# A change to a kernel

A Trainium2 kernel in raw Bass. Each change is traced through the code before it is run; then its result is given, and at the end why.

## The inputs

From the reference program:

~~~python
kernel_name = 'mk_decoder_preln_d1_seqx_r8_e365d6'
~~~

The reference program's inputs, by name, type and shape:

~~~text
x: float32 [8, 128, 512]
ctx_4096: float32 [8, 128, 512]
L0_attn_Wq: float32 [512, 512]
L0_attn_Wk: float32 [128, 512]
L0_attn_Wv: float32 [128, 512]
L0_attn_Wo: float32 [512, 512]
L0_xattn_Wq: float32 [512, 4096]
L0_xattn_Wk: float32 [512, 512]
L0_xattn_Wv: float32 [512, 512]
L0_xattn_Wo: float32 [4096, 512]
L0_ffn_gate_w: float32 [512, 8]
L0_ffn_up_w: float32 [512, 1024]
L0_ffn_down_w: float32 [1024, 512]
L0_ffn_fc1_w: float32 [512, 256]
L0_ffn_fc2_w: float32 [256, 512]
L0_ffn_expert_w: float32 [256, 256]
L0_ffn_ln_gamma: float32 [512]
L0_ffn_ln_beta: float32 [512]
~~~

## The kernel

This version passes the check below. Parts that the changes do not touch are left out, as marked.

~~~python
from contextlib import ExitStack
import numpy as np
import concourse.bass as bass
from concourse import mybir
F32 = mybir.dt.float32
F32R = mybir.dt.float32r
ALU = mybir.AluOpType
ACT = mybir.ActivationFunctionType
AX = mybir.AxisListType
P = 128
NB = 8
D = 512
KC = D // P
EPS = 1e-5
SH, SKV, SD = 32, 8, 16
SG = SH // SKV
S_SCALE = 1.0 / float(np.sqrt(SD))
MASKED = -float(2.0 ** 126)
XH, XKV, XD = 32, 4, 128
XG = XH // XKV
KEYS = 2 * P
X_SCALE = 1.0 / float(np.sqrt(XD))
DUOS = NB * XG // 2
PB = XG // 2
INT, LAT, NE = 1024, 256, 8
IC, LC = INT // P, LAT // P
KB = 1024
def decoder_layer(nc, x, ctx, s_wq, s_wk, s_wv, s_wo, x_wq, x_wk, x_wv, x_wo, gate_w, up_w, down_w,
                  fc1_w, fc2_w, expert_w, gamma, beta, rope, out):
    with ExitStack() as stack:
        def sem(name):
            return stack.enter_context(nc.semaphore(name))
        at, cursor = {}, 16512
        for region, size in (("X", 16 * KB), ("XT", 32 * KB), ("WQ", 32 * KB), ("WO", 32 * KB),
                             ("Q", 32 * KB), ("O", 16 * KB), ("KV", 12 * KB), ("P", 8 * KB),
                             ("PT", 8 * KB), ("ST", 8 * KB), ("F", 9 * KB + 512), ("C", 2 * KB)):
            at[region] = cursor
            cursor += size
        def sb(name, region, kb, shape, dt=F32):
            return nc.alloc_sbuf_tensor_at(name, [P, *shape], dt, offset=at[region] + int(kb * KB))
        def f32(ap):
            return ap.bitcast(F32)
# ... lines 43 to 52 left out
        top8 = sb("top8", "C", 1.5625, [2, NE])
        route = sb("route", "C", 1.6875, [2])
        mv1 = sb("mv1", "C", 1.71875, [2])
        rstd1 = sb("rstd1", "C", 1.8125, [1])
        var1 = sb("var1", "C", 1.84375, [1])
        stats1 = sb("stats1", "C", 1.875, [6])
        XTh = sb("XTh", "XT", 0, [KC, NB * P], F32R)
        XTl = sb("XTl", "XT", 16, [KC, NB * P], F32R)
        SQh = sb("SQh", "WO", 0, [KC, D], F32R)
        SQl = sb("SQl", "WO", 8, [KC, D], F32R)
        SOh = sb("SOh", "WO", 16, [SG, D], F32R)
        SOl = sb("SOl", "WO", 24, [SG, D], F32R)
        XKh = sb("XKh", "Q", 0, [KC, D], F32R)
        XKl = sb("XKl", "Q", 8, [KC, D], F32R)
        XVh = sb("XVh", "Q", 16, [KC, D], F32R)
        XVl = sb("XVl", "Q", 24, [KC, D], F32R)
        SKVh = sb("SKVh", "KV", 0, [KC, 2 * P], F32R)
        SKVl = sb("SKVl", "KV", 4, [KC, 2 * P], F32R)
        xnTh = sb("xnTh", "KV", 8, [KC, P], F32R)
        xnTl = sb("xnTl", "KV", 10, [KC, P], F32R)
        KVst = sb("KVst", "O", 0, [XKV, 1024], F32R)
        Kbdh = sb("Kbdh", "WQ", 0, [KC, D], F32R)
        QTh = sb("QTh", "WQ", 8, [KC, P], F32R)
        KTh = sb("KTh", "WQ", 10, [KC, P], F32R)
        HTh = sb("HTh", "WQ", 12, [KC, KEYS], F32R)
        Kbdl = sb("Kbdl", "WQ", 16, [KC, D], F32R)
        QTl = sb("QTl", "WQ", 24, [KC, P], F32R)
        KTl = sb("KTl", "WQ", 26, [KC, P], F32R)
        HTl = sb("HTl", "WQ", 28, [KC, KEYS], F32R)
        Pa = sb("Pa", "P", 0, [3, D])
        cx = sb("cx", "P", 6, [D])
        PTah = sb("PTah", "PT", 0, [2, D], F32R)
        PTal = sb("PTal", "PT", 4, [2, D], F32R)
        xn = sb("xn", "ST", 0, [D])
        xn2 = sb("xn2", "ST", 2, [D])
        kr = sb("kr", "ST", 4, [D])
        mask_r = sb("mask_r", "ST", 6.5, [P], F32R)
        a_max = sb("a_max", "ST", 7, [SH])
        a_nb = sb("a_nb", "ST", 7.125, [SH])
        a_sum = sb("a_sum", "ST", 7.25, [SH])
        a_rec = sb("a_rec", "ST", 7.375, [SH])
        mask_f = sb("mask_f", "ST", 7.5, [P])
        VBW = P + SD
        Vbdh = sb("Vbdh", "F", 0, [SKV * VBW], F32R)
        Vbdl = sb("Vbdl", "F", 4.5, [SKV * VBW], F32R)
        OTh, OTl = PTah[:, 0, :], PTal[:, 0, :]
        temp_h = sb("temp_h", "XT", 0, [KC, NB * P])
        temp_l = sb("temp_l", "XT", 16, [KC, NB * P])
        last2, last1 = slice((NB - 2) * P, (NB - 1) * P), slice((NB - 1) * P, NB * P)
        rope_q1, rope_q2, q_rot = temp_h[:, :, last1], temp_l[:, :, last1], temp_l[:, :, last2]
        rope_k1, rope_k2 = temp_h[:, 0, last2], temp_h[:, 1, last2]
        q_first = sb("q_first", "PT", 0, [KC, P])
        rawQ = sb("rawQ", "O", 0, [KC, D])
        rawO = sb("rawO", "O", 8, [KC, D])
        rawOg = sb("rawOg", "XT", 0, [KC, D])
        rawKV = sb("rawKV", "P", 0, [2, D])
        rawXK = sb("rawXK", "XT", 8, [KC, D])
        rawXV = sb("rawXV", "XT", 16, [KC, D])
        WQh = sb("WQh", "WQ", 0, [XG, KC, P], F32R)
        WQl = sb("WQl", "WQ", 16, [XG, KC, P], F32R)
        WOh = sb("WOh", "WO", 0, [XG, D], F32R)
        WOl = sb("WOl", "WO", 16, [XG, D], F32R)
        Qh = sb("Qh", "Q", 0, [2, XG, KEYS], F32R)
        Ql = sb("Ql", "Q", 16, [2, XG, KEYS], F32R)
        Oh = sb("Oh", "O", 0, [2, XG, P], F32R)
        Ol = sb("Ol", "O", 8, [2, XG, P], F32R)
        KV = sb("KV", "KV", 0, [3, 1024], F32R)
        Pb = sb("Pb", "P", 0, [4, 2, KEYS])
        PTh = sb("PTh", "PT", 0, [2, D], F32R)
        PTl = sb("PTl", "PT", 4, [2, D], F32R)
        raw = sb("raw", "ST", 0, [4, D])
        raw_first = sb("raw_first", "WO", 0, [XG, D])
        b_max = sb("b_max", "F", 8, [4, 2])
        b_nb = sb("b_nb", "F", 8.0625, [4, 2])
        b_sum = sb("b_sum", "F", 8.125, [4, 2])
        b_rec = sb("b_rec", "F", 8.1875, [4, 2])
        UPh = sb("UPh", "WQ", 0, [KC, INT], F32R)
        UPl = sb("UPl", "WQ", 16, [KC, INT], F32R)
        DNh = sb("DNh", "XT", 0, [IC, D], F32R)
        DNl = sb("DNl", "XT", 16, [IC, D], F32R)
        F1h = sb("F1h", "Q", 0, [KC, LAT], F32R)
        F2h = sb("F2h", "Q", 4, [LC, D], F32R)
        HBh = sb("HBh", "Q", 8, [IC, KEYS], F32R)
        F1l = sb("F1l", "Q", 16, [KC, LAT], F32R)
        F2l = sb("F2l", "Q", 20, [LC, D], F32R)
        HBl = sb("HBl", "Q", 24, [IC, KEYS], F32R)
        EXh = sb("EXh", "KV", 8, [LC, LAT], F32R)
        EXl = sb("EXl", "KV", 10, [LC, LAT], F32R)
        xn3 = sb("xn3", "F", 0, [2, D])
        GTh = sb("GTh", "F", 4, [KC, P], F32R)
        GTl = sb("GTl", "F", 6, [KC, P], F32R)
        gate_raw = sb("gate_raw", "F", 8.5, [KC, NE])
        X3h = sb("X3h", "KV", 0, [KC, KEYS], F32R)
        X3l = sb("X3l", "KV", 4, [KC, KEYS], F32R)
        gam = sb("gam", "WO", 0, [D])
        bet = sb("bet", "WO", 2, [D])
        ysh = sb("ysh", "WO", 12, [2, D])
        yy = sb("yy", "WO", 16, [2, D])
        yo = sb("yo", "WO", 20, [2, D])
        xb = sb("xb", "WO", 24, [2, D])
        lgT = sb("lgT", "WO", 28, [KEYS])
        logits = sb("logits", "WO", 29.25, [2, NE])
        hr = sb("hr", "O", 0, [2, D])
        hq = sb("hq", "O", 4, [2, D])
        LTh = sb("LTh", "O", 8, [LC, KEYS], F32R)
        LTl = sb("LTl", "O", 10, [LC, KEYS], F32R)
        ETh = sb("ETh", "O", 12, [LC, KEYS], F32R)
        ETl = sb("ETl", "O", 14, [LC, KEYS], F32R)
        kv_scratch = nc.dram_tensor("kv_scratch", (XKV, NB, P, 1024), F32, kind="Internal").ap()
        bank = [stack.enter_context(nc.psum_tensor(f"bank{i}", [P, 512], F32)) for i in range(8)]
        def split3(pe, dst, lh, ll, rh, rl, start, stop):
            pe.matmul(dst, lh, rh, start=start, stop=False)
            pe.matmul(dst, lh, rl, start=False, stop=False)
            return pe.matmul(dst, ll, rh, start=False, stop=stop)
        ld_x0, ld_x, ld_q, ld_kv, ld_o, ld_xk, ld_xv, ld_rope, ld_cx, st_kv, st_xt = (sem(n) for n in (
            "ld_x0", "ld_x", "ld_q", "ld_kv", "ld_o", "ld_xk", "ld_xv", "ld_rope", "ld_cx", "st_kv", "st_xt"))
        g_const, g_rstd1, g_rstd, g_kbd, g_norm, g_xw = (sem(n) for n in (
            "g_const", "g_rstd1", "g_rstd", "g_kbd", "g_norm", "g_xw"))
        pe_w, pe_xn, pe_ht, pe_qkv, pe_kvp, pe_qk, pe_s, pe_pt, pe_pv, pe_wo = (sem(n) for n in (
            "pe_w", "pe_xn", "pe_ht", "pe_qkv", "pe_kvp", "pe_qk", "pe_s", "pe_pt", "pe_pv", "pe_wo"))
        a_w, a_xn, a_ht, a_v, a_kvp, a_qk, a_exp, a_pt, a_o = (sem(n) for n in (
            "a_w", "a_xn", "a_ht", "a_v", "a_kvp", "a_qk", "a_exp", "a_pt", "a_o"))
        a_wog, a_xw, v_xw = sem("a_wog"), sem("a_xw"), sem("v_xw")
        v_c, v_w, v_st, v_xn, v_xnl, v_htl, v_rt, v_qr, v_vl, v_kvl, v_qkl, v_kbd, v_mx, v_nb, \
            v_rec, v_ptl, v_ol, v_x2, v_st2, v_xn2 = (sem(n) for n in (
                "v_c", "v_w", "v_st", "v_xn", "v_xnl", "v_htl", "v_rt", "v_qr", "v_vl", "v_kvl",
                "v_qkl", "v_kbd", "v_mx", "v_nb", "v_rec", "v_ptl", "v_ol", "v_x2", "v_st2", "v_xn2"))
        b_ld_first = sem("b_ld_first")
        b_ld = [sem(f"b_ld{i}") for i in range(4)]
        b_kv = [sem(f"b_kv{i}") for i in range(3)]
        b_pe_q, b_pe_s, b_pe_pt, b_pe_pv, b_pe_wo = (sem(n) for n in (
            "b_pe_q", "b_pe_s", "b_pe_pt", "b_pe_pv", "b_pe_wo"))
        b_a_w, b_a_q, b_a_exp, b_a_pt, b_a_o = (sem(n) for n in (
            "b_a_w", "b_a_q", "b_a_exp", "b_a_pt", "b_a_o"))
        b_v_mx, b_v_nb, b_v_rec, b_v_pt, b_v_q, b_v_o, b_v_x = (sem(n) for n in (
            "b_v_mx", "b_v_nb", "b_v_rec", "b_v_pt", "b_v_q", "b_v_o", "b_v_x"))
        b_g_w, b_g_norm = sem("b_g_w"), sem("b_g_norm")
        ld_gate, c_ld, c_out = sem("ld_gate"), sem("c_ld"), [sem("c_out0"), sem("c_out1")]
        c_pe_x, c_pe_g, c_pe_gt, c_pe_h, c_pe_l, c_pe_e, c_pe_y = (sem(n) for n in (
            "c_pe_x", "c_pe_g", "c_pe_gt", "c_pe_h", "c_pe_l", "c_pe_e", "c_pe_y"))
        c_a_x, c_a_g, c_a_hr, c_a_h, c_a_l, c_a_y = (sem(n) for n in (
            "c_a_x", "c_a_g", "c_a_hr", "c_a_h", "c_a_l", "c_a_y"))
        c_v_g0, c_v_st, c_v_xn, c_v_x, c_v_h2, c_v_h, c_v_l, c_v_r, c_v_y, c_v_n = (
            sem(n) for n in ("c_v_g0", "c_v_st", "c_v_xn", "c_v_x", "c_v_h2", "c_v_h", "c_v_l",
                             "c_v_r", "c_v_y", "c_v_n"))
        c_g_r, c_g_xb = sem("c_g_r"), sem("c_g_xb")
        W0 = XG
        WPG = 2 * XG
        ffn_chunks = (
            [(up_w[kc * P:(kc + 1) * P, n * D:(n + 1) * D], UPh[:, kc, n * D:(n + 1) * D],
              UPl[:, kc, n * D:(n + 1) * D]) for kc in range(KC) for n in range(INT // D)]
            + [(fc1_w[c * 2 * P:(c + 1) * 2 * P, :].rearrange("(k p) n -> p k n", p=P),
                F1h[:, 2 * c:2 * c + 2, :], F1l[:, 2 * c:2 * c + 2, :]) for c in range(KC // 2)]
            + [(fc2_w[c * P:(c + 1) * P, :], F2h[:, c, :], F2l[:, c, :]) for c in range(LC)]
            + [(down_w[c * P:(c + 1) * P, :], DNh[:, c, :], DNl[:, c, :]) for c in range(IC)]
            + [(expert_w.rearrange("(k p) n -> p k n", p=P), EXh[:, :, :], EXl[:, :, :])])
        NUP = KC * INT // D
        NFC = KC // 2 + LC
        NF = len(ffn_chunks)
        def wq_src(g, h):
            return x_wq.rearrange("(k p) (h n) -> h p k n", p=P, n=XD)[XG * g + h]
        def wo_src(g, h):
            return x_wo.rearrange("(h p) n -> h p n", p=XD)[XG * g + h]
        def chunk_steps(last):
            steps = [((0, 0, 1, 2, 3, 4, 5, 5)[h], "wo", h) for h in range(XG)]
            if not last:
                steps += [(17 + h, "wq", h) for h in range(XG)]
            else:
                steps += [(17 + i, "ffn", i) for i in range(NUP)]
                steps += [(24 + (i - NUP) // 2, "ffn", i) for i in range(NUP, NUP + NFC)]
                steps += [(26 + (i - NUP - NFC) * 2 // 3, "ffn", i) for i in range(NUP + NFC, NF)]
            return steps
        def raw_view(slot, dst):
            v = raw[:, slot, :]
            if len(dst.shape) == 3:
                v = v.rearrange("p (k n) -> p k n", k=dst.shape[1])
            return v
        def targets(kind, i):
            if kind == "wo":
                return WOh[:, i, :], WOl[:, i, :]
            if kind == "wq":
                return WQh[:, i, :, :], WQl[:, i, :, :]
            return ffn_chunks[i][1:]
        WBANK = (2, 3, 4, 5, 6, 7, 4, 5, 6, 7)
        QBANK = (2, 3, 5, 4)
        LN3_STEPS = (22, 24)
        VBANK = (4, 1)
        block = stack.enter_context(nc.Block())
        @block.sync
        def _(sp):
            sp.dma_start(x_res[:, 0, :], x[0]).then_inc(ld_x0, 16)
            sp.dma_start(rope_t[:], rope).then_inc(ld_rope, 16)
            sp.dma_start(rawQ[:], s_wq.rearrange("(m p) n -> p m n", p=P)).then_inc(ld_q, 16)
            sp.dma_start(rawKV[:, 0, :], s_wk).then_inc(ld_kv, 16)
            sp.dma_start(rawKV[:, 1, :], s_wv).then_inc(ld_kv, 16)
            sp.dma_start(rawO[:], s_wo.rearrange("(m p) n -> p m n", p=P)).then_inc(ld_o, 16)
            sp.dma_start(rawXK[:], x_wk.rearrange("(k p) n -> p k n", p=P)).then_inc(ld_xk, 16)
            sp.dma_start(rawXV[:], x_wv.rearrange("(k p) n -> p k n", p=P)).then_inc(ld_xv, 16)
            sp.dma_start(x_res[:, 1:, :], x[1:].rearrange("b t d -> t b d")).then_inc(ld_x, 16)
            sp.dma_start(cx[:], ctx[0]).then_inc(ld_cx, 16)
            sp.sem_inc(st_xt, 32)
            sp.sem_inc(st_kv, 16)
            def keep(b):
                sp.wait_ge(v_htl, 2 * b + 2)
                for src, dst in ((HTh, XTh), (HTl, XTl)):
                    sp.dma_start(f32(dst[:].rearrange("p k (b n) -> p b k n", b=NB)[:, b]),
                                 f32(src[:, :, P:KEYS])).then_inc(st_xt, 16)
            def store_kv(b):
                sp.wait_ge(v_kvl, 4 * b + 8)
                sp.dma_start(kv_scratch[:, b].rearrange("g p n -> p g n"), f32(KVst[:])).then_inc(st_kv, 16)
            with sp.Fori(0, NB - 1) as b:
                next_ctx = sp.snap(b + 1)
                sp.wait_ge(pe_ht, 2 * b + 1)
                sp.dma_start(cx[:], ctx[next_ctx]).then_inc(ld_cx, 16)
                keep(b)
                store_kv(b)
            sp.wait_ge(pe_qkv, 2 * NB)
            for h in range(XG):
                sp.dma_start(raw_first[:, h, :].rearrange("p (k n) -> p k n", k=KC), wq_src(0, h)).then_inc(b_ld_first, 16)
            sp.wait_ge(st_kv, 16 * NB)
            for b in range(3):
                sp.dma_start(f32(KV[:, b, :]), kv_scratch[0, b]).then_inc(b_kv[b], 16)
            keep(NB - 1)
            sp.wait_ge(pe_pv, NB)
            sp.dma_start(gate_raw[:], gate_w.rearrange("(k p) n -> p k n", p=P)).then_inc(ld_gate, 16)
            store_kv(NB - 1)
            sp.wait_ge(st_kv, 16 * NB + 16)
            sp.wait_ge(pe_ht, 2 * NB)
            def first_loads(g):
                for n in range(4):
                    src = wo_src(g, n)
                    sp.wait_ge(b_g_w, W0 + WPG * g + n - 3)
                    sp.dma_start(raw[:, n, :], src).then_inc(b_ld[n], 16)
# ... lines 286 to 323 left out
        def _(gp):
# ... lines 325 to 333 left out
            def inv_std1(b):
                gp.wait_ge(v_st, b + 1)
                gp.tensor_tensor(rstd1[:], var1[:], half[:], ALU.pow).then_inc(g_rstd1, 1)
# ... lines 337 to 345 left out
            def diagonal_keys(b, ms):
                for m in ms:
                    gp.wait_ge(a_qk, 2 * b + 2)
                    src = f32(KTh[:, m, :]).unsqueeze(1).to_broadcast([P, SG, P])
                    gp.tensor_tensor(Kbdh[:, m, :].rearrange("p (c k) -> p c k", c=SG), src,
                                     bd_mask[:].unsqueeze(2).to_broadcast([P, SG, P]), ALU.mult).then_inc(g_kbd, 1)
            def lo_part(src, count, dst, hi):
                gp.wait_ge(b_a_w, count)
                gp.tensor_tensor(dst, src, f32(hi), ALU.subtract).then_inc(b_g_w, 1)
            def first_wq_lo(h):
                lo_part(raw_first[:, h, :].rearrange("p (k n) -> p k n", k=KC), h + 1, WQl[:, h, :, :], WQh[:, h, :, :])
            def batch(b, last):
                for j in range(SKV):
# ... lines 359 to 362 left out
                    gp.tensor_tensor(pj, pj, a_rec[:, SG * j:SG * j + SG].unsqueeze(2).to_broadcast([P, SG, P]),
                                     ALU.mult).then_inc(g_norm, 1)
                if not last:
                    diagonal_keys(b + 1, (0, 1))
# ... lines 367 to 380 left out
            def norm(g, k):
                gp.wait_ge(b_v_rec, DUOS * g + k + 1)
                pk = Pb[:, k % 4, :, :]
                gp.tensor_tensor(pk, pk, b_rec[:, k % 4, :].unsqueeze(2).to_broadcast([P, 2, KEYS]),
                                 ALU.mult).then_inc(b_g_norm, 1)
            def inv_std(n):
                gp.wait_ge(c_v_st, n)
                gp.tensor_tensor(rstd[:], var_eps[:], half[:], ALU.pow).then_inc(c_g_r, 1)
# ... lines 389 to 408 left out
            def pair(c, last):
                for t in range(2):
                    gp.wait_ge(c_ld, 32)
                    gp.wait_ge(c_v_n, 6 * c + 6)
                    gp.tensor_tensor(xb[:, t, :], x_res[:, 2 * c + t, :], bet[:], ALU.add).then_inc(c_g_xb, 1)
                for t in range(2 if last else 4):
                    inv_std(4 * c + t + 3)
# ... lines 416 to 419 left out
        def _(pe):
# ... lines 421 to 431 left out
            def turn_xn(b):
                pe.wait_ge(v_xn, b + 1)
                for kc in range(KC):
                    op = pe.transpose(bank[0][:, kc * P:(kc + 1) * P], xn[:, kc * P:(kc + 1) * P], ident[:])
                op.then_inc(pe_xn, 1)
            def q_product(kcs):
                for kc in kcs:
                    op = split3(pe, bank[1][:], xnTh[:, kc, :], xnTl[:, kc, :], SQh[:, kc, :], SQl[:, kc, :],
                                kc == 0, kc == KC - 1)
                if KC - 1 in kcs:
                    op.then_inc(pe_qkv, 1)
            def kv_product(kcs):
                for kc in kcs:
                    op = split3(pe, bank[0][:, 0:2 * P], xnTh[:, kc, :], xnTl[:, kc, :], SKVh[:, kc, :],
                                SKVl[:, kc, :], kc == 0, kc == KC - 1)
                if KC - 1 in kcs:
                    op.then_inc(pe_qkv, 1)
            def turn_qk(b, q):
                pe.wait_ge(v_qr, 2 * b + 2)
                for m in range(KC):
                    op = pe.transpose(bank[2][:, m * P:(m + 1) * P], q[:, m, :], ident[:])
                op.then_inc(pe_qk, 1)
                for m in range(KC):
                    op = pe.transpose(bank[3][:, m * P:(m + 1) * P], kr[:, m * P:(m + 1) * P], ident[:])
                op.then_inc(pe_qk, 1)
            def turn_context(b):
                pe.wait_ge(ld_cx, 16 * b + 16)
                for kc in range(KC):
                    op = pe.transpose(bank[1][:, kc * P:(kc + 1) * P], cx[:, kc * P:(kc + 1) * P], ident[:])
                op.then_inc(pe_ht, 1)
            def cross_values(t, kcs):
                for kc in kcs:
                    op = split3(pe, bank[VBANK[t]][:], HTh[:, kc, t * P:(t + 1) * P], HTl[:, kc, t * P:(t + 1) * P],
                                XVh[:, kc, :], XVl[:, kc, :], kc == 0, kc == KC - 1)
                if KC - 1 in kcs:
                    op.then_inc(pe_kvp, 1)
            def cross_keys(n):
                for gg in range(2):
                    g = 2 * n + gg
                    dst = bank[6 + n][:, gg * KEYS:(gg + 1) * KEYS]
                    for kc in range(KC):
                        op = split3(pe, dst, XKh[:, kc, g * XD:(g + 1) * XD], XKl[:, kc, g * XD:(g + 1) * XD],
                                    HTh[:, kc, :], HTl[:, kc, :], kc == 0, kc == KC - 1)
                op.then_inc(pe_kvp, 1)
# ... lines 476 to 489 left out
            def queries(g_count, head, pair, bk):
                pe.wait_ge(b_g_w, g_count)
                for kc in range(KC):
                    op = split3(pe, bank[bk][:, (head % 2) * KEYS:(head % 2 + 1) * KEYS],
                                WQh[:, head, kc, :], WQl[:, head, kc, :],
                                XTh[:, kc, pair * KEYS:(pair + 1) * KEYS], XTl[:, kc, pair * KEYS:(pair + 1) * KEYS],
                                kc == 0, kc == KC - 1)
                op.then_inc(b_pe_q, 1)
# ... lines 498 to 508 left out
                def values(j):
                    pe.wait_ge(v_ptl, SKV * b + j + 1)
                    if j == 0:
                        pe.wait_ge(v_vl, b + 1)
                        pe.wait_ge(a_v, b + 1)
                    op = split3(pe, bank[7][:], Vbdh[:, j * P:(j + 1) * P], Vbdl[:, j * P:(j + 1) * P],
                                PTah[:, j % 2, :], PTal[:, j % 2, :], j == 0, j == SKV - 1)
                    if j == SKV - 1:
                        op.then_inc(pe_pv, 1)
# ... lines 518 to 614 left out
            def out_piece(g, b, i):
                pe.wait_ge(b_v_o, DUOS * g + PB * b + i + 2)
                pe.wait_ge(b_g_w, W0 + WPG * g + 2 * i + 2)
                if i == 0:
                    pe.wait_ge(b_v_x, NB * g + b + 1)
                for h in range(2):
                    head = 2 * i + h
                    op = split3(pe, bank[7][:], Oh[:, b % 2, head, :], Ol[:, b % 2, head, :], WOh[:, head, :],
                                WOl[:, head, :], head == 0, head == XG - 1)
                op.then_inc(b_pe_wo, 1)
            def turn_x3(c):
                for t in range(2):
                    pe.wait_ge(c_v_xn, 2 * c + t + 1)
                    for kc in range(KC):
                        op = pe.transpose(bank[2 + t][:, kc * P:(kc + 1) * P], xn3[:, t, kc * P:(kc + 1) * P],
                                          ident[:])
                    op.then_inc(c_pe_x, 1)
# ... lines 632 to 686 left out
            def pair(c, last):
                pe.wait_ge(c_v_x, 2 * c + 2)
                pe.wait_ge(c_v_y, 2 * c + 1)
                for kc in range(KC):
                    op = split3(pe, bank[0][:, 0:KEYS], GTh[:, kc, :], GTl[:, kc, :], X3h[:, kc, :], X3l[:, kc, :],
                                kc == 0, kc == KC - 1)
                op.then_inc(c_pe_g, 1)
                pe.wait_ge(c_v_y, 2 * c + 2)
                for m in range(LC):
                    for kc in range(KC):
                        op = split3(pe, bank[1][:, m * KEYS:(m + 1) * KEYS], F1h[:, kc, m * P:(m + 1) * P],
                                    F1l[:, kc, m * P:(m + 1) * P], X3h[:, kc, :], X3l[:, kc, :], kc == 0, kc == KC - 1)
                op.then_inc(c_pe_l, 1)
                for n in range(IC // 2):
                    for mm in range(2):
                        m = 2 * n + mm
                        for kc in range(KC):
                            op = split3(pe, bank[2 + n][:, mm * KEYS:(mm + 1) * KEYS], UPh[:, kc, m * P:(m + 1) * P],
                                        UPl[:, kc, m * P:(m + 1) * P], X3h[:, kc, :], X3l[:, kc, :],
                                        kc == 0, kc == KC - 1)
                    op.then_inc(c_pe_h, 1)
                    if n == 0:
                        pe.wait_ge(c_a_g, c + 2)
                        for t in range(2):
                            op = pe.transpose(bank[0][:, KEYS + t * P:KEYS + (t + 1) * P],
                                              lgT[:, t * P:(t + 1) * P], ident[:])
                        op.then_inc(c_pe_gt, 1)
                    if n == 1:
                        pe.wait_ge(b_g_w, W0 + WPG * (XKV - 1) + XG + NF)
                        pe.wait_ge(c_v_l, 2 * c + 1)
                        for m in range(LC):
                            for kc in range(LC):
                                op = split3(pe, bank[1][:, m * KEYS:(m + 1) * KEYS], EXh[:, kc, m * P:(m + 1) * P],
                                            EXl[:, kc, m * P:(m + 1) * P], LTh[:, kc, :], LTl[:, kc, :],
                                            kc == 0, kc == LC - 1)
                        op.then_inc(c_pe_e, 1)
                pe.wait_ge(c_v_l, 2 * c + 2)
                pe.wait_ge(c_v_r, c + 1)
                for t in range(2):
                    for kc in range(LC):
                        op = split3(pe, bank[t][:], ETh[:, kc, t * P:(t + 1) * P], ETl[:, kc, t * P:(t + 1) * P],
                                    F2h[:, kc, :], F2l[:, kc, :], kc == 0, kc == LC - 1)
                    op.then_inc(c_pe_y, 1)
                if not last:
                    pe.wait_ge(c_v_h, 4 * c + 2)
                    turn_x3(c + 1)
                pe.wait_ge(b_v_x, NB * XKV + 1)
                for t in range(2):
                    for m in range(IC):
                        if t == 0 and m % 2 == 0:
                            pe.wait_ge(c_v_h, 4 * c + m // 2 + 1)
                        op = split3(pe, bank[6 + t][:], HBh[:, m, t * P:(t + 1) * P], HBl[:, m, t * P:(t + 1) * P],
                                    DNh[:, m, :], DNl[:, m, :], m == 0, m == IC - 1)
                    op.then_inc(c_pe_y, 1)
            with pe.Fori(0, NB // 2 - 1) as c:
                pair(c, False)
            pair(NB // 2 - 1, True)
        @block.scalar
        def _(act):
            def hi(dst, src):
                return act.activation(dst, src, ACT.Copy)
            def weight_a(n):
                act.wait_ge(pe_w, n + 1)
                if n < 4:
                    dst = SQh[:, n, :]
                elif n < 6:
                    dst = SKVh[:, 2 * (n - 4):2 * (n - 4) + 2, :].rearrange("p k n -> p (k n)")
                else:
                    dst = SOh[:, n - 6, :]
                hi(dst, bank[WBANK[n]][:]).then_inc(a_w, 1)
            def xn_hi(b):
                act.wait_ge(pe_xn, b + 1)
                hi(xnTh[:], bank[0][:].rearrange("p (k n) -> p k n", k=KC)).then_inc(a_xn, 1)
            def values_hi(b):
                act.wait_ge(pe_qkv, 2 * b + 2)
                hi(Vbdh[:].rearrange("p (j c) -> p j c", c=VBW)[:, :, 0:SD],
                   bank[0][:, P:2 * P].rearrange("p (j d) -> p j d", j=SKV)).then_inc(a_v, 1)
            def qk_hi(b):
                act.wait_ge(pe_qk, 2 * b + 1)
                hi(QTh[:], bank[2][:].rearrange("p (k n) -> p k n", k=KC)).then_inc(a_qk, 1)
                act.wait_ge(pe_qk, 2 * b + 2)
                hi(KTh[:], bank[3][:].rearrange("p (k n) -> p k n", k=KC)).then_inc(a_qk, 1)
            def context_hi(b):
                act.wait_ge(pe_ht, 2 * b + 1)
                hi(HTh[:, :, 0:P], bank[1][:].rearrange("p (k n) -> p k n", k=KC)).then_inc(a_ht, 1)
            def latents_hi(b):
                act.wait_ge(pe_ht, 2 * b + 2)
                act.wait_ge(st_xt, 32 * b + 32)
                hi(HTh[:, :, P:KEYS], bank[0][:].rearrange("p (k n) -> p k n", k=KC)).then_inc(a_ht, 1)
            def cross_values_hi(b, t):
                act.wait_ge(pe_kvp, 4 * b + 3 * t + 1)
                hi(KVst[:, :, 2 * KEYS + t * P:2 * KEYS + (t + 1) * P],
                   bank[VBANK[t]][:].rearrange("p (g n) -> p g n", g=XKV)).then_inc(a_kvp, 1)
            def cross_keys_hi(b, n):
                act.wait_ge(pe_kvp, 4 * b + n + 2)
                hi(KVst[:, 2 * n:2 * n + 2, 0:KEYS],
                   bank[6 + n][:].rearrange("p (g n) -> p g n", g=2)).then_inc(a_kvp, 1)
            def probs(b, j):
                act.wait_ge(v_nb, SKV * b + j + 1)
                if j >= 3:
                    act.wait_ge(pe_pt, SKV * b + j - 2)
                for c in range(SG):
                    h = SG * j + c
                    op = act.activation(Pa[:, j % 3, c * P:(c + 1) * P], bank[2 + j % 3][:, c * P:(c + 1) * P],
                                        ACT.Exp, bias=a_nb[:, h:h + 1], scale=S_SCALE, accum_out=a_sum[:, h:h + 1])
                op.then_inc(a_exp, 1)
            def first_wq(h):
                act.wait_ge(b_ld_first, 16 * XG)
                hi(WQh[:, h, :, :], raw_first[:, h, :].rearrange("p (k n) -> p k n", k=KC)).then_inc(b_a_w, 1)
# ... lines 796 to 839 left out
            act.wait_ge(v_c, 2)
            values_hi(0)
            act.wait_ge(ld_xv, 16)
            hi(XVh[:], rawXV[:]).then_inc(a_xw, 1)
            for j in range(3):
                probs(0, j)
            with act.Fori(0, NB - 1) as b:
                batch(b, False)
            batch(NB - 1, True)
            def weight(slot, loads, hi_dst):
                act.wait_ge(b_ld[slot], 16 * loads)
                hi(hi_dst, raw_view(slot, hi_dst)).then_inc(b_a_w, 1)
            def probs_b(g, k):
                act.wait_ge(b_v_nb, DUOS * g + k + 1)
                for h in range(2):
                    op = act.activation(Pb[:, k % 4, h, :], bank[k % 3][:, h * KEYS:(h + 1) * KEYS], ACT.Exp,
                                        bias=b_nb[:, k % 4, h:h + 1], scale=X_SCALE,
                                        accum_out=b_sum[:, k % 4, h:h + 1])
                op.then_inc(b_a_exp, 1)
            def queries(count, fill, parity, bk=6):
                act.wait_ge(b_pe_q, 2 * count)
                hi(Qh[:, parity, 2 * fill:2 * fill + 2, :],
                   bank[bk][:].rearrange("p (h n) -> p h n", h=2)).then_inc(b_a_q, 1)
            act.wait_ge(pe_kvp, 4 * NB)
            act.wait_ge(st_xt, 32 * NB + 32)
            for h in range(6, XG):
                first_wq(h)
            for f in range(4):
                queries(f + 1, f, 0, QBANK[f])
            probs_b(0, 0)
            probs_b(0, 1)
            act.wait_ge(b_g_w, W0)
            act.wait_ge(ld_gate, 16)
            act.wait_ge(c_v_g0, 2)
            hi(GTh[:, :, 0:NE], gate_raw[:]).then_inc(c_a_g, 1)
            def outputs(g, k):
                act.wait_ge(b_pe_pv, DUOS * g + k + 1)
                b, i = k // PB, k % PB
                hi(Oh[:, b % 2, 2 * i:2 * i + 2, :],
                   bank[5][:, 0:KEYS].rearrange("p (h n) -> p h n", h=2)).then_inc(b_a_o, 1)
            def group(g, last):
                chunks = chunk_steps(last)
                for k in range(DUOS):
                    act.wait_ge(b_pe_pt, DUOS * g + k + 1)
                    hi(PTh[:, k % 2, :], bank[3 + k % 2][:]).then_inc(b_a_pt, 1)
                    if k + 2 < DUOS:
                        probs_b(g, k + 2)
                    elif not last:
                        probs_b(g + 1, k + 2 - DUOS)
                    for n, (step, kind, i) in enumerate(chunks):
                        if step == k:
                            if kind == "wo":
                                act.wait_ge(b_pe_wo, PB * NB * g + 1)
                            elif kind == "wq" or i < NUP:
                                act.wait_ge(b_pe_q, XG + DUOS * g + 17 + i)
                            elif i < NUP + NFC:
                                act.wait_ge(b_pe_s, DUOS * g + 24)
                            elif i < NF - 1:
                                act.wait_ge(b_pe_q, XG + DUOS * g + 24)
                            else:
                                act.wait_ge(b_pe_pv, DUOS * g + 24)
                            weight(n % 4, 4 * g + n // 4 + 1, targets(kind, i)[0])
                    if k % 2 == 1 and (k < DUOS - XG or not last):
                        queries(4 + 16 * g + k // 2 + 1, (k % XG) // 2, (k // XG + 1) % 2)
                    if k:
                        outputs(g, k - 1)
                outputs(g, DUOS - 1)
            with act.Fori(0, XKV - 1) as g:
                group(g, False)
            group(XKV - 1, True)
            def x3_hi(c):
                for t in range(2):
                    act.wait_ge(c_pe_x, 2 * c + t + 1)
                    hi(X3h[:, :, t * P:(t + 1) * P],
                       bank[2 + t][:].rearrange("p (k n) -> p k n", k=KC)).then_inc(c_a_x, 1)
            def pair(c, last):
                act.wait_ge(c_pe_g, c + 1)
                hi(lgT[:], bank[0][:, 0:KEYS]).then_inc(c_a_g, 1)
                act.wait_ge(c_pe_l, c + 1)
                hi(LTh[:].rearrange("p m n -> p (m n)"), bank[1][:]).then_inc(c_a_l, 1)
                for n in range(IC // 2):
                    act.wait_ge(c_pe_h, 4 * c + n + 1)
                    act.activation(hr[:, n % 2, :], bank[2 + n][:], ACT.Relu).then_inc(c_a_hr, 1)
                    if n == 2:
                        act.wait_ge(c_pe_e, c + 1)
                        hi(ETh[:].rearrange("p m n -> p (m n)"), bank[1][:]).then_inc(c_a_l, 1)
                    act.wait_ge(c_v_h2, 4 * c + n + 1)
                    hi(HBh[:, 2 * n:2 * n + 2, :].rearrange("p m n -> p (m n)"), hq[:, n % 2, :]).then_inc(c_a_h, 1)
                if not last:
                    x3_hi(c + 1)
                for t in range(2):
                    act.wait_ge(c_pe_y, 4 * c + 3 + t)
                    hi(ysh[:, t, :], bank[6 + t][:]).then_inc(c_a_y, 1)
            x3_hi(0)
            with act.Fori(0, NB // 2 - 1) as c:
                pair(c, False)
            pair(NB // 2 - 1, True)
        @block.vector
        def _(dve):
            def lo(dst, src, hi_part):
                return dve.tensor_tensor(dst, src, f32(hi_part), ALU.subtract)
            dve.memset(f32(Vbdh[:]), 0.0).then_inc(v_c, 1)
            dve.memset(f32(Vbdl[:]), 0.0).then_inc(v_c, 1)
            dve.wait_ge(g_const, 6)
            dve.tensor_copy(ident_r[:], ident[:]).then_inc(v_c, 1)
            dve.tensor_copy(mask_r[:], mask_f[:]).then_inc(v_c, 1)
            def ln1_stats(b):
                dve.drain()
                dve.bn_stats(stats1[:], x_res[:, b, :])
                dve.drain()
                dve.bn_aggr(mv1[:], stats1[:])
                dve.drain()
                dve.tensor_scalar(var1[:], mv1[:, 1:2], EPS, None, ALU.add).then_inc(v_st, 1)
            def weight_a(n):
                dve.wait_ge(a_w, n + 1)
                if n < 4:
                    dst, h = SQl[:, n, :], SQh[:, n, :]
                elif n < 6:
                    dst = SKVl[:, 2 * (n - 4):2 * (n - 4) + 2, :].rearrange("p k n -> p (k n)")
                    h = SKVh[:, 2 * (n - 4):2 * (n - 4) + 2, :].rearrange("p k n -> p (k n)")
                else:
                    dst, h = SOl[:, n - 6, :], SOh[:, n - 6, :]
                lo(dst, bank[WBANK[n]][:], h).then_inc(v_w, 1)
            def norm_stats(src, sem_st):
                dve.drain()
                dve.bn_stats(stats[:], src)
                dve.drain()
                dve.bn_aggr(mv[:], stats[:])
                dve.drain()
                dve.tensor_scalar(var_eps[:], mv[:, 1:2], EPS, None, ALU.add).then_inc(sem_st, 1)
            cosf, sinf = rope_t[:, 0:SD], rope_t[:, SD:2 * SD]
            HD = SD // 2
            def ln1(b):
                dve.wait_ge(g_rstd1, b + 1)
                dve.tensor_scalar(xn[:], x_res[:, b, :], mv1[:, 0:1], rstd1[:], ALU.subtract,
                                  ALU.mult).then_inc(v_xn, 1)
            def ln1_lo(b):
                dve.wait_ge(a_xn, b + 1)
                lo(xnTl[:], bank[0][:].rearrange("p (k n) -> p k n", k=KC), xnTh[:]).then_inc(v_xnl, 1)
            def rotate(src, t1, t2, m, nh):
                s4, a4, b4 = (t.rearrange("p (m h d) -> p m h d", m=m, d=SD) if len(t.shape) == 2 else
                              t.rearrange("p m (h d) -> p m h d", d=SD) for t in (src, t1, t2))
                cos4 = cosf.unsqueeze(1).unsqueeze(1).to_broadcast([P, m, nh, SD])
                sin4 = [sinf[:, n * HD:(n + 1) * HD].unsqueeze(1).unsqueeze(1).to_broadcast([P, m, nh, HD])
                        for n in range(2)]
                dve.tensor_tensor(a4, s4, cos4, ALU.mult).then_inc(v_rt, 1)
                dve.tensor_tensor(b4[:, :, :, 0:HD], s4[:, :, :, HD:SD], sin4[0], ALU.mult).then_inc(v_rt, 1)
                dve.tensor_tensor(b4[:, :, :, HD:SD], s4[:, :, :, 0:HD], sin4[1], ALU.mult).then_inc(v_rt, 1)
            def rope_q(b, t1, t2, q):
                dve.wait_ge(pe_qkv, 2 * b + 1)
                rotate(bank[1][:], t1, t2, KC, SH // KC)
                dve.wait_ge(v_rt, 6 * b + 3)
                dve.tensor_tensor(q, t1, t2, ALU.add).then_inc(v_qr, 1)
            def rope_k(b, t1, t2):
                dve.wait_ge(pe_qkv, 2 * b + 2)
                rotate(bank[0][:, 0:P], t1, t2, 1, SKV)
                dve.wait_ge(v_rt, 6 * b + 6)
                k1, k2 = (t.rearrange("p (j d) -> p j d", d=SD).unsqueeze(2).to_broadcast([P, SKV, SG, SD])
                          for t in (t1, t2))
                dve.tensor_tensor(kr[:].rearrange("p (j g d) -> p j g d", j=SKV, g=SG), k1, k2,
                                  ALU.add).then_inc(v_qr, 1)
            def values_lo(b):
                dve.wait_ge(a_v, b + 1)
                vv = [t[:].rearrange("p (j c) -> p j c", c=VBW)[:, :, 0:SD] for t in (Vbdl, Vbdh)]
                lo(vv[0], bank[0][:, P:2 * P].rearrange("p (j d) -> p j d", j=SKV), vv[1]).then_inc(v_vl, 1)
            def qk_lo(b):
                dve.wait_ge(a_qk, 2 * b + 1)
                lo(QTl[:], bank[2][:].rearrange("p (k n) -> p k n", k=KC), QTh[:]).then_inc(v_qkl, 1)
                dve.wait_ge(a_qk, 2 * b + 2)
                lo(KTl[:], bank[3][:].rearrange("p (k n) -> p k n", k=KC), KTh[:]).then_inc(v_qkl, 1)
            def diagonal_keys(b, ms):
                dve.wait_ge(v_qkl, 2 * b + 2)
                for m in ms:
                    dve.tensor_tensor(Kbdl[:, m, :].rearrange("p (c k) -> p c k", c=SG),
                                      f32(KTl[:, m, :]).unsqueeze(1).to_broadcast([P, SG, P]),
                                      bd_mask[:].unsqueeze(2).to_broadcast([P, SG, P]), ALU.mult).then_inc(v_kbd, 1)
            def latents(b, t):
                dve.wait_ge(a_ht, 2 * b + t + 1)
                src = bank[1 - t][:].rearrange("p (k n) -> p k n", k=KC)
                cols = slice(t * P, (t + 1) * P)
                lo(HTl[:, :, cols], src, HTh[:, :, cols]).then_inc(v_htl, 1)
            def cross_values_lo(b, t):
                dve.wait_ge(a_kvp, 4 * b + 3 * t + 1)
                lo(KVst[:, :, 3 * KEYS + t * P:3 * KEYS + (t + 1) * P],
                   bank[VBANK[t]][:].rearrange("p (g n) -> p g n", g=XKV),
                   KVst[:, :, 2 * KEYS + t * P:2 * KEYS + (t + 1) * P]).then_inc(v_kvl, 1)
            def cross_keys_lo(b, n):
                dve.wait_ge(a_kvp, 4 * b + n + 2)
                lo(KVst[:, 2 * n:2 * n + 2, KEYS:2 * KEYS], bank[6 + n][:].rearrange("p (g n) -> p g n", g=2),
                   KVst[:, 2 * n:2 * n + 2, 0:KEYS]).then_inc(v_kvl, 1)
            def maxima(b, j):
                dve.wait_ge(pe_s, SKV * b + j + 1)
                hs = slice(SG * j, SG * j + SG)
                dve.tensor_reduce(a_max[:, hs], bank[2 + j % 3][:].rearrange("p (c k) -> p c k", c=SG), AX.X,
                                  ALU.max).then_inc(v_mx, 1)
                dve.wait_ge(v_mx, SKV * b + j + 1)
                dve.tensor_scalar(a_nb[:, hs], a_max[:, hs], -S_SCALE, None, ALU.mult).then_inc(v_nb, 1)
            def reciprocals_a(b, j):
                dve.wait_ge(a_exp, SKV * b + j + 1)
                hs = slice(SG * j, SG * j + SG)
                dve.reciprocal(a_rec[:, hs], a_sum[:, hs]).then_inc(v_rec, 1)
            def batch(b, last, stats_ahead):
# ... lines 1042 to 1066 left out
                dve.wait_ge(pe_wo, b + 1)
                dve.tensor_tensor(x_res[:, b, :], x_res[:, b, :], bank[7][:], ALU.add).then_inc(v_x2, 1)
                norm_stats(x_res[:, b, :], v_st2)
                dve.wait_ge(g_rstd, b + 1)
                dve.tensor_scalar(xn2[:], x_res[:, b, :], mv[:, 0:1], rstd[:], ALU.subtract,
                                  ALU.mult).then_inc(v_xn2, 1)
                cross_values_lo(b, 0)
                latents(b, 1)
# ... lines 1075 to 1119 left out
            def maxima_b(g, k):
                dve.wait_ge(b_pe_s, DUOS * g + k + 1)
                dve.tensor_reduce(b_max[:, k % 4, :], bank[k % 3][:].rearrange("p (h k) -> p h k", h=2), AX.X,
                                  ALU.max).then_inc(b_v_mx, 1)
                dve.wait_ge(b_v_mx, DUOS * g + k + 1)
                dve.tensor_scalar(b_nb[:, k % 4, :], b_max[:, k % 4, :], -X_SCALE, None, ALU.mult).then_inc(b_v_nb, 1)
            def reciprocals(g, k):
                dve.wait_ge(b_a_exp, DUOS * g + k + 1)
                dve.reciprocal(b_rec[:, k % 4, :], b_sum[:, k % 4, :]).then_inc(b_v_rec, 1)
            def queries(count, fill, parity, bk=6):
                dve.wait_ge(b_a_q, count)
                lo(Ql[:, parity, 2 * fill:2 * fill + 2, :], bank[bk][:].rearrange("p (h n) -> p h n", h=2),
                   Qh[:, parity, 2 * fill:2 * fill + 2, :]).then_inc(b_v_q, 1)
            def residual(g, b):
                dve.wait_ge(b_pe_wo, PB * NB * g + PB * b + PB + 1)
                dve.tensor_tensor(x_res[:, b, :], x_res[:, b, :], bank[7][:], ALU.add).then_inc(b_v_x, 1)
            dve.memset(f32(GTh[:]), 0.0).then_inc(c_v_g0, 1)
            dve.memset(f32(GTl[:]), 0.0).then_inc(c_v_g0, 1)
            dve.wait_ge(c_v_g0, 2)
            dve.sem_inc(b_v_pt, 2)
            dve.sem_inc(b_v_o, 1)
            dve.sem_inc(b_v_x, 1)
            def ln3(c, t, n):
                dve.wait_ge(c_g_r, n)
                dve.tensor_scalar(xn3[:, t, :], x_res[:, 2 * c + t, :], mv[:, 0:1], rstd[:], ALU.subtract,
                                  ALU.mult).then_inc(c_v_xn, 1)
            def x3_lo(c):
                for t in range(2):
                    dve.wait_ge(c_a_x, 2 * c + t + 1)
                    lo(X3l[:, :, t * P:(t + 1) * P], bank[2 + t][:].rearrange("p (k n) -> p k n", k=KC),
                       X3h[:, :, t * P:(t + 1) * P]).then_inc(c_v_x, 1)
            for f in range(4):
                queries(f + 1, f, 0, QBANK[f])
            for k in range(2):
                maxima_b(0, k)
            for k in range(2):
                reciprocals(0, k)
            dve.wait_ge(c_a_g, 1)
            lo(GTl[:, :, 0:NE], gate_raw[:], GTh[:, :, 0:NE]).then_inc(c_v_g0, 1)
            def outputs(g, k):
                dve.wait_ge(b_a_o, DUOS * g + k + 1)
                b, i = k // PB, k % PB
                lo(Ol[:, b % 2, 2 * i:2 * i + 2, :], bank[5][:, 0:KEYS].rearrange("p (h n) -> p h n", h=2),
                   Oh[:, b % 2, 2 * i:2 * i + 2, :]).then_inc(b_v_o, 1)
            def group(g, last):
                for k in range(DUOS):
                    gg, kk = (g, k + 2) if k + 2 < DUOS else (g + 1, k + 2 - DUOS)
                    ahead = k + 2 < DUOS or not last
                    if ahead:
                        maxima_b(gg, kk)
                    dve.wait_ge(b_a_pt, DUOS * g + k + 1)
                    lo(PTl[:, k % 2, :], bank[3 + k % 2][:], PTh[:, k % 2, :]).then_inc(b_v_pt, 1)
                    if ahead:
                        reciprocals(gg, kk)
                    if k >= PB and k % PB == PB - 1:
                        residual(g, k // PB - 1)
                    if k % 2 == 1 and (k < DUOS - XG or not last):
                        queries(4 + 16 * g + k // 2 + 1, (k % XG) // 2, (k // XG + 1) % 2)
                    if k:
                        outputs(g, k - 1)
                    if last:
                        if k - 2 in LN3_STEPS:
                            ln3(0, LN3_STEPS.index(k - 2), LN3_STEPS.index(k - 2) + 1)
                        if k in LN3_STEPS:
                            norm_stats(x_res[:, LN3_STEPS.index(k), :], c_v_st)
                outputs(g, DUOS - 1)
                if last:
                    x3_lo(0)
                residual(g, NB - 1)
            with dve.Fori(0, XKV - 1) as g:
                group(g, False)
            group(XKV - 1, True)
            def pair(c, last):
                dve.wait_ge(c_a_l, 2 * c + 1)
                lo(LTl[:].rearrange("p m n -> p (m n)"), bank[1][:],
                   LTh[:].rearrange("p m n -> p (m n)")).then_inc(c_v_l, 1)
                for n in range(IC // 2):
                    dve.wait_ge(c_a_hr, 4 * c + n + 1)
                    dve.scalar_tensor_tensor(out=hq[:, n % 2, :], in0=bank[2 + n][:], scalar=0.0, in1=hr[:, n % 2, :],
                                             op0=ALU.max, op1=ALU.mult).then_inc(c_v_h2, 1)
                    if n == 2:
                        dve.wait_ge(c_a_l, 2 * c + 2)
                        lo(ETl[:].rearrange("p m n -> p (m n)"), bank[1][:],
                           ETh[:].rearrange("p m n -> p (m n)")).then_inc(c_v_l, 1)
                    dve.wait_ge(c_a_h, 4 * c + n + 1)
                    lo(HBl[:, 2 * n:2 * n + 2, :].rearrange("p m n -> p (m n)"), hq[:, n % 2, :],
                       HBh[:, 2 * n:2 * n + 2, :].rearrange("p m n -> p (m n)")).then_inc(c_v_h, 1)
                    if n == 1:
                        dve.wait_ge(c_pe_gt, c + 1)
                        dve.tensor_copy(logits[:], bank[0][:, KEYS:2 * KEYS].rearrange(
                            "p (t n) -> p t n", t=2)[:, :, 0:NE])
                        dve.drain()
                        for t in range(2):
                            dve.max(top8[:, t, :], logits[:, t, :])
                        dve.drain()
                        dve.tensor_tensor(route[:], top8[:, :, 0], top8[:, :, 1], ALU.add).then_inc(c_v_r, 1)
                    if not last and n in (0, 2):
                        norm_stats(x_res[:, 2 * c + 2 + n // 2, :], c_v_st)
                        ln3(c + 1, n // 2, 4 * c + 3 + n // 2)
                if not last:
                    x3_lo(c + 1)
                for t in range(2):
                    dve.wait_ge(c_a_y, 2 * c + t + 1)
                    dve.wait_ge(c_v_r, c + 1)
                    dve.scalar_tensor_tensor(out=yy[:, t, :], in0=bank[t][:], scalar=route[:, t:t + 1],
                                             in1=ysh[:, t, :], op0=ALU.mult, op1=ALU.add).then_inc(c_v_y, 1)
                    norm_stats(yy[:, t, :], c_v_st)
                    dve.wait_ge(c_g_r, 4 * c + t + (3 if last else 5))
                    dve.scalar_tensor_tensor(out=yy[:, t, :], in0=yy[:, t, :], scalar=mv[:, 0:1], in1=gam[:],
                                             op0=ALU.subtract, op1=ALU.mult).then_inc(c_v_n, 1)
                    dve.wait_ge(c_v_n, 6 * c + 3 * t + 7)
                    dve.wait_ge(c_g_xb, 2 * c + t + 1)
                    dve.wait_ge(c_out[t], 16 * c + 16)
                    dve.scalar_tensor_tensor(out=yo[:, t, :], in0=yy[:, t, :], scalar=rstd[:], in1=xb[:, t, :],
                                             op0=ALU.mult, op1=ALU.add).then_inc(c_v_n, 2)
            dve.sem_inc(c_v_y, 2)
            dve.sem_inc(c_v_n, 6)
            with dve.Fori(0, NB // 2 - 1) as c:
                pair(c, False)
            pair(NB // 2 - 1, True)
def rope_tables():
    f = np.float32
    inv = (f(1.0) / np.power(f(500000.0), np.arange(0, SD, 2, dtype=np.float32) / f(SD))).astype(f)
    wavelen = (f(2.0 * np.pi) / inv).astype(f)
    lo, hi, factor, ctx = f(1.0), f(4.0), f(32.0), f(1024)
    freq = np.where(wavelen > ctx / lo, inv / factor, inv).astype(f)
    smooth = ((ctx / wavelen - lo) / (hi - lo)).astype(f)
    smoothed = ((f(1.0) - smooth) * freq / factor + smooth * freq).astype(f)
    medium = ~(wavelen < ctx / lo) & ~(wavelen > ctx / hi)
    freq = np.where(medium, smoothed, freq).astype(f)
    ang = (np.arange(P, dtype=np.float32)[:, None] * freq[None, :]).astype(f)
    cos, sin = np.cos(ang), np.sin(ang)
    return np.concatenate([cos, cos, -sin, sin], axis=1).astype(f)
_INS = ["x", "ctx_4096", "L0_attn_Wq", "L0_attn_Wk", "L0_attn_Wv", "L0_attn_Wo", "L0_xattn_Wq", "L0_xattn_Wk",
        "L0_xattn_Wv", "L0_xattn_Wo", "L0_ffn_gate_w", "L0_ffn_up_w", "L0_ffn_down_w", "L0_ffn_fc1_w",
        "L0_ffn_fc2_w", "L0_ffn_expert_w", "L0_ffn_ln_gamma", "L0_ffn_ln_beta"]
def kernel(**inputs):
    import numpy as _np
    import concourse.bacc as _bacc
    from concourse import mybir as _mybir
    from concourse.bass_utils import run_bass_kernel_spmd as _run
    nc = _bacc.Bacc("TRN2", target_bir_lowering=False, num_devices=1)
    arrays, args = {}, []
    for name in _INS:
        a = _np.ascontiguousarray(inputs[name])
        arrays[f"in_{name}_dram"] = a
        args.append(nc.dram_tensor(f"in_{name}_dram", a.shape, _mybir.dt.from_np(a.dtype), kind="ExternalInput").ap())
    table = rope_tables()
    arrays["rope_dram"] = table
    args.append(nc.dram_tensor("rope_dram", table.shape, _mybir.dt.from_np(table.dtype), kind="ExternalInput").ap())
    args.append(nc.dram_tensor("out_0_dram", (NB, P, D), F32, kind="ExternalOutput").ap())
    decoder_layer(nc, *args)
    r = _run(nc, [arrays], core_ids=[0])
    return r.results[0]["out_0_dram"]
~~~

## The check

Each version is built for the chip and then run in the instruction-level simulator with its race detector on. The run must end, and the outputs must be finite and agree with the reference within bounds. A version can fail by a data race, a semaphore race, a deadlock, NaN or inf, wrong values, a read of memory that it has not written, or a refusal by the build. The simulator fills memory that was never written with NaN and refuses most reads of bytes that still belong to an earlier tile. The race detector takes semaphore waits and drains, with what follows from them, as order. Queue order serves between TensorE's matmuls and transposes, except in the row-tile case below; on another engine it does not order a compute instruction's write after an earlier compute instruction's read, whatever the distance. It also counts as data races, when nothing orders them, two engines on one PSUM bank and 32-partition quadrant, reads included; two matmuls from different row tiles of one tiling mode into one bank and quadrant; and two Pool instructions in which different Q7 cores both read or both write the same 16 partitions, the cores being counted from each operand's start partition. A wait on an engine's compute instruction covers its earlier compute instructions. Most reads of SBUF or PSUM bytes last written under another tensor's name are refused, padding included.

## Change 1, to the kernel above

~~~diff
--- before.py
+++ after.py
@@ -146,7 +146,7 @@
         X3l = sb("X3l", "KV", 4, [KC, KEYS], F32R)
         gam = sb("gam", "WO", 0, [D])
         bet = sb("bet", "WO", 2, [D])
-        ysh = sb("ysh", "WO", 12, [2, D])
+        yr = sb("yr", "WO", 12, [2, D])
         yy = sb("yy", "WO", 16, [2, D])
         yo = sb("yo", "WO", 20, [2, D])
         xb = sb("xb", "WO", 24, [2, D])
@@ -190,8 +190,8 @@
         ld_gate, c_ld, c_out = sem("ld_gate"), sem("c_ld"), [sem("c_out0"), sem("c_out1")]
         c_pe_x, c_pe_g, c_pe_gt, c_pe_h, c_pe_l, c_pe_e, c_pe_y = (sem(n) for n in (
             "c_pe_x", "c_pe_g", "c_pe_gt", "c_pe_h", "c_pe_l", "c_pe_e", "c_pe_y"))
-        c_a_x, c_a_g, c_a_hr, c_a_h, c_a_l, c_a_y = (sem(n) for n in (
-            "c_a_x", "c_a_g", "c_a_hr", "c_a_h", "c_a_l", "c_a_y"))
+        c_a_x, c_a_g, c_a_hr, c_a_h, c_a_l = (sem(n) for n in (
+            "c_a_x", "c_a_g", "c_a_hr", "c_a_h", "c_a_l"))
         c_v_g0, c_v_st, c_v_xn, c_v_x, c_v_h2, c_v_h, c_v_l, c_v_r, c_v_y, c_v_n = (
             sem(n) for n in ("c_v_g0", "c_v_st", "c_v_xn", "c_v_x", "c_v_h2", "c_v_h", "c_v_l",
                              "c_v_r", "c_v_y", "c_v_n"))
@@ -927,9 +927,6 @@
                     hi(HBh[:, 2 * n:2 * n + 2, :].rearrange("p m n -> p (m n)"), hq[:, n % 2, :]).then_inc(c_a_h, 1)
                 if not last:
                     x3_hi(c + 1)
-                for t in range(2):
-                    act.wait_ge(c_pe_y, 4 * c + 3 + t)
-                    hi(ysh[:, t, :], bank[6 + t][:]).then_inc(c_a_y, 1)
             x3_hi(0)
             with act.Fori(0, NB // 2 - 1) as c:
                 pair(c, False)
@@ -1216,13 +1213,14 @@
                     if not last and n in (0, 2):
                         norm_stats(x_res[:, 2 * c + 2 + n // 2, :], c_v_st)
                         ln3(c + 1, n // 2, 4 * c + 3 + n // 2)
+                for t in range(2):
+                    dve.wait_ge(c_pe_y, 4 * c + 1 + t)
+                    dve.tensor_scalar(yr[:, t, :], bank[t][:], route[:, t:t + 1], None, ALU.mult).then_inc(c_v_y, 1)
                 if not last:
                     x3_lo(c + 1)
                 for t in range(2):
-                    dve.wait_ge(c_a_y, 2 * c + t + 1)
-                    dve.wait_ge(c_v_r, c + 1)
-                    dve.scalar_tensor_tensor(out=yy[:, t, :], in0=bank[t][:], scalar=route[:, t:t + 1],
-                                             in1=ysh[:, t, :], op0=ALU.mult, op1=ALU.add).then_inc(c_v_y, 1)
+                    dve.wait_ge(c_pe_y, 4 * c + 3 + t)
+                    dve.tensor_tensor(yy[:, t, :], yr[:, t, :], bank[6 + t][:], ALU.add)
                     norm_stats(yy[:, t, :], c_v_st)
                     dve.wait_ge(c_g_r, 4 * c + t + (3 if last else 5))
                     dve.scalar_tensor_tensor(out=yy[:, t, :], in0=yy[:, t, :], scalar=mv[:, 0:1], in1=gam[:],
~~~

### Trace

1. The hunks, in order.
   - `ysh = sb("ysh", "WO", 12, [2, D])` becomes `yr`, with the same offset, shape and dtype.
   - Semaphore `c_a_y` is dropped from the list.
   - ScalarE `pair`: the final loop goes, with its waits `c_pe_y >= 4c+3+t`, its reads of banks 6 and 7 and its writes of `ysh`.
   - VectorE `pair`, before `x3_lo(c + 1)`: a new loop waits `c_pe_y >= 4c+1+t`, reads `bank[t]` and `route`, writes `yr[:, t, :]` and increments `c_v_y`.
   - VectorE `pair`, final loop: the waits on `c_a_y` and `c_v_r` and the combined multiply-add go. A wait `c_pe_y >= 4c+3+t` and an add of `yr[:, t, :]` and `bank[6 + t]` into `yy[:, t, :]`, with no increment, replace them.

2. The rename. `yr` takes 4 KiB at WO+12, which is where `WOh` heads 6 and 7 lie, so the total does not grow. Can the first write of `yr` meet a pending access to `WOh`? TensorE reads `WOh` in `out_piece`, and GpSimd reads it in the low-part subtraction. The first `yr` write waits `c_pe_y >= 1`. TensorE raises that after every `out_piece`, and after `pe.wait_ge(b_g_w, W0 + WPG * (XKV - 1) + XG + NF)` in trip 0, which covers GpSimd's work. The later read of `yr` is under the same name, so the naming rule holds.

3. The removed `c_a_y`. Its only printed increment and its only printed wait both go. The WO region's other printed users do not name it. Parts of the GpSimd and sync blocks are left out; the printed lines give them no reason to use it.

4. The removed ScalarE wait on `c_pe_y`. Which accesses relied on it? In trip c+1 ScalarE writes `HBh` n=0, which TensorE read in trip c's down product. ScalarE now waits `c_pe_h >= 4(c+1)+1`, raised by a TensorE instruction after that product; a wait covers the engine's earlier instructions. `lgT` is guarded by `c_pe_g >= c+2`, and `LTh` by `c_pe_l >= c+2`. `hr` slot 0 was last read by VectorE at n=2 of trip c. TensorE's trip c+1 begins with `pe.wait_ge(c_v_y, 2 * c + 3)`, and `c_v_y` is raised after that read, so `c_pe_h` carries the order. `ETh` is guarded by `c_pe_e`. These close.

5. Counts of `c_pe_y` and `c_v_y`. TensorE raises `c_pe_y` four times per trip: 4c+1 and 4c+2 after banks 0 and 1, then 4c+3 and 4c+4 after banks 6 and 7. For c=0 the new waits are 1, 2, 3, 4; for c=2 they are 9, 10, 11, 12; for c=3 they are 13 to 16. Each names the right bank. `c_v_y` starts at 2 from `dve.sem_inc(c_v_y, 2)` and gains 2 per trip. TensorE in trip 1 needs 3 before bank 0 and 4 before bank 1, and these are now the `yr` reads of those banks. Correct.

6. Could the earlier wait make a cycle? VectorE stops at `c_pe_y >= 4c+1`. TensorE reaches that increment after `c_v_l >= 2c+2` and `c_v_r >= c+1`, both raised inside the n loop before the new loop. Then `turn_x3(c + 1)` needs `c_v_xn`, raised by `ln3` at n=0 and n=2, and the down product needs `c_v_h` up to 4c+4, raised at n=3. All precede the new waits in the VectorE queue, so there is no cycle.

7. `route` lost its direct wait. Is its read ordered after its write? TensorE executes `pe.wait_ge(c_v_r, c + 1)` before the product that raises `c_pe_y` to 4c+1, and VectorE waits for that value. The order follows from the semaphore. The next trip's write of `route` comes after the drains of `norm_stats`.

8. Banks 6 and 7, now read by VectorE. TensorE's next write of bank 6 is in trip c+1, after `pe.wait_ge(c_v_h, 4 * c + m // 2 + 1)`, which for c+1 and m=0 is 4c+5. That increment is a VectorE instruction later than both adds of trip c. Both banks are covered. In the same trip, bank 7 is written while bank 6 is read: different banks. While `yr[0]` reads bank 0, TensorE may be writing bank 1, 2 or 3, which are different banks too.

9. Operands. `tensor_scalar` takes one PSUM tensor and an SBUF [P, 1] fp32 scalar; the add takes one SBUF and one PSUM tensor. The Trainium skill's PSUM page allows VectorE at most one PSUM tensor input, and both keep to it. Outputs are fp32 in SBUF. Legal.

10. `yy` after the add. The add has no increment, but `norm_stats(yy[:, t, :], c_v_st)` opens with `dve.drain()`, so `bn_stats` reads `yy` after a drain. The add's overwrite of `yy` from the previous trip also stands behind drains.

11. `yr` itself is both written and read by VectorE. Writer: `dve.tensor_scalar(yr[:, t, :], ...).then_inc(c_v_y, 1)`. Reader: `dve.tensor_tensor(yy[:, t, :], yr[:, t, :], bank[6 + t][:], ALU.add)`. What orders the reader after the writer? In trip 3, the last, the VectorE sequence is: wait 13, write `yr[0]`, wait 14, write `yr[1]`, wait 15, read `yr[0]`. There is no drain and no wait on `c_v_y` in it.

12. Does `c_pe_y >= 15` imply that `yr[0]` was written? TensorE between 14 and 15 waits only on `b_v_x` and on `c_v_h` up to 16. The `c_v_h` increments belong to the `HBl` subtractions, which come before the `yr` writes. TensorE's `c_v_y` waits stand at the head of the next trip. So no path leads from the `yr[0]` write through TensorE to the read.

13. In trips 0 to 2 `x3_lo(c + 1)` lies between. It waits `c_a_x`, raised by ScalarE after `c_pe_x`, raised by `turn_x3`, which waits `c_v_xn` and `c_v_h`. None of these follows from the `yr` writes. The two subtractions add distance but no drain or wait. The Trainium skill's VectorE page says that the flush between operations does not make a read after a write on the same engine safe and that a semaphore is needed. It also records that one intervening operation removed the stale read on the chip, so the chip might well return the right value here. The check, however, counts waits and drains as order.

14. `yr[1]`: its read comes after the t=0 pass, whose `norm_stats` drains three times, so that read is ordered. The next trip's overwrite of either half also follows drains. Only `yr[0]` is exposed, in every trip, starting with c=0.

15. Weighing. Counts, banks, overwrites, liveness and operands all hold. The read of `yr[:, 0, :]` has no ordering by wait or drain on any schedule, and the arithmetic would otherwise be equivalent, so wrong values are less likely to come first. The forecast is a data race on `yr` between the VectorE multiply and the VectorE add. The remaining doubt is whether the detector grants order to a same-engine read behind an intervening operation.

Verdict before the run: it fails with a data race (chance of passing: 10 in 100).

### Result

The version failed with a data race.

~~~text
RaceCondition: Single-core race (core 0)
READ(yr_150) without proper synchronization with prior op WRITE(yr_150) which is DVE instruction #1299, but this READ is only synchronized with DVE instructions through #1298.
Prior Instruction I-7985 : DVE TensorScalarPtr wait:S[c_pe_y]>=R[DVE_tmp_7901] out=[dt.float32@yr_150_set:[[1024, 128], [1, 512]]] in=[dt.float32@bank0_set:[[512, 128], [1, 512]], dt.float32@route_60_set:[[2, 128], [1, 1]]] op0=AluOpType.mult reverse0=False op1=AluOpType.bypass reverse1=False apply_transpose=False is_tensor_scalar_addr=False is_scalar_tensor_tensor=False is_tensor_tensor_scan=False negate_second_output=False  update:S[c_v_y]++1
Current Instruction I-7995 : DVE TensorTensor wait:S[c_pe_y]>=R[DVE_tmp_7921] out=[dt.float32@yy_151_set:[[1024, 128], [1, 512]]] in=[dt.float32@yr_150_set:[[1024, 128], [1, 512]], dt.float32@bank6_set:[[512, 128], [1, 512]]] op=AluOpType.add 
~~~

## Trying a fix

Steps 11 to 14 found this fault. I-7985, instruction #1299, is the `bank0` multiply that writes `yr[:, 0, :]`; I-7995 is the `bank6` add that reads it, ordered only through #1298. The repair tried here makes VectorE wait for its own `c_v_y` increments.

~~~diff
--- before.py
+++ after.py
@@ -1220,4 +1220,5 @@
                     x3_lo(c + 1)
                 for t in range(2):
+                    dve.wait_ge(c_v_y, 2 * c + 4)
                     dve.wait_ge(c_pe_y, 4 * c + 3 + t)
                     dve.tensor_tensor(yy[:, t, :], yr[:, t, :], bank[6 + t][:], ALU.add)
~~~

`c_v_y` starts at 2 and gains 2 per trip, so 2c+4 is reached exactly when both `yr` writes of trip c are complete: 4 for c=0, 10 for c=3. Both increments precede the wait in the VectorE queue, so it cannot deadlock, and the next increment comes after it. The remaining risk is a second fault that the first one hid, such as an ordering lost with the ScalarE waits; step 4 finds those closed. Chance of passing: 90 in 100.

The patched version passed the check.

The run confirms the cause and the forecast, in the simulator only, the patched version not having been run on a chip. The patch cures the fault and keeps the change. At t=0 it asks slightly more than needed: 2c+3 already covers `yr[:, 0, :]`, and 2c+4 also waits for the `yr[:, 1, :]` multiply. At t=1 the wait is already met.

## Why change 1 failed

The deciding rule is the check's: on VectorE, a read after a write needs a wait or drain that follows the write. Before the change the product of `bank[t]` and `route` stayed inside one `scalar_tensor_tensor` and never lay in SBUF. Its other input, `ysh`, came from ScalarE behind the wait on `c_a_y`.

On a chip (not run), the `yr[1]` multiply always lies between. The Trainium skill's VectorE page says queue order does not protect such a read, yet in its measured cases one intervening operation removed the staleness. Harm is unlikely, though the page does not measure this pair.

The trace in hindsight. Steps 11 and 12 decided it, and both hold; step 13 extends them to the trips with `x3_lo`.

Step 8's list, "bank 1, 2 or 3", is incomplete: banks 6 and 7 may also be in use during the `yr[0]` read, with the same conclusion.

The failing result settles step 15's doubt: an intervening operation gives no order in this check. Step 14's claim that `yr[1]` is already covered fits the message, which names only t=0, but the patched version does not test it, since its wait covers both halves. Steps 2 and 3 rested partly on left-out lines, and the patched version's pass agrees with them.

To carry over. When a fused VectorE operation is split into a write and a later read of an SBUF intermediate, look for a wait or drain that follows the write itself; a wait on TensorE's count covers only the VectorE work TensorE had waited for.
